# A change to a kernel

A Trainium2 kernel in Tile. Each change is traced through the code before it is run; then its result is given, and at the end why.

## The inputs

From the reference program:

~~~python
kernel_name = 'mk_xattn_seq_d4_seqx_r4_b4bd35'
~~~

The reference program's inputs, by name, type and shape:

~~~text
x: float32 [4, 512, 512]
ctx_2048: float32 [4, 512, 512]
mask_Bx1xSxS2_ff0: float32 [4, 1, 512, 512]
mask_BxS2_ik0: int32 [4, 512]
L0_xattn_Wq: float32 [512, 512]
L0_xattn_bq: float32 [512]
L0_xattn_Wk: float32 [512, 128]
L0_xattn_bk: float32 [128]
L0_xattn_Wv: float32 [512, 128]
L0_xattn_bv: float32 [128]
L0_xattn_Wo: float32 [512, 512]
L0_xattn_bo: float32 [512]
L0_xattn_gamma: float32 [512]
L0_xattn_beta: float32 [512]
L1_xattn_ln1_w: float32 [512]
L1_xattn_ln1_b: float32 [512]
L1_xattn_ln2_w: float32 [512]
L1_xattn_ln2_b: float32 [512]
L1_xattn_maa_x: float32 [512]
L1_xattn_maa_w: float32 [512]
L1_xattn_maa_k: float32 [512]
L1_xattn_maa_v: float32 [512]
L1_xattn_maa_r: float32 [512]
L1_xattn_maa_g: float32 [512]
L1_xattn_maa_w1: float32 [512, 160]
L1_xattn_maa_w2: float32 [5, 32, 512]
L1_xattn_time_decay: float32 [512]
L1_xattn_decay_w1: float32 [512, 64]
L1_xattn_decay_w2: float32 [64, 512]
L1_xattn_faaaa: float32 [32, 16, 1]
L1_xattn_Wr: float32 [512, 512]
L1_xattn_Wk: float32 [512, 512]
L1_xattn_Wv: float32 [512, 512]
L1_xattn_Wg: float32 [512, 512]
L1_xattn_Wo: float32 [512, 512]
L1_xattn_gn_w: float32 [512]
L1_xattn_gn_b: float32 [512]
L1_xattn_fmaa_k: float32 [512]
L1_xattn_fmaa_r: float32 [512]
L1_xattn_fWk: float32 [512, 512]
L1_xattn_fWr: float32 [512, 512]
L1_xattn_fWv: float32 [512, 512]
L2_xattn_ln1_w: float32 [512]
L2_xattn_ln1_b: float32 [512]
L2_xattn_ln2_w: float32 [512]
L2_xattn_ln2_b: float32 [512]
L2_xattn_maa_x: float32 [512]
L2_xattn_maa_w1: float32 [512, 160]
L2_xattn_maa_w2: float32 [5, 32, 512]
L2_xattn_maa_stack: float32 [5, 512]
L2_xattn_time_decay: float32 [512]
L2_xattn_decay_w1: float32 [512, 64]
L2_xattn_decay_w2: float32 [64, 512]
L2_xattn_faaaa: float32 [32, 16]
L2_xattn_Wr: float32 [512, 512]
L2_xattn_Wk: float32 [512, 512]
L2_xattn_Wv: float32 [512, 512]
L2_xattn_Wg: float32 [512, 512]
L2_xattn_Wo: float32 [512, 512]
L2_xattn_gn_w: float32 [512]
L2_xattn_gn_b: float32 [512]
L2_xattn_ffn_maa_k: float32 [512]
L2_xattn_ffn_maa_r: float32 [512]
L2_xattn_ffn_Wk: float32 [512, 512]
L2_xattn_ffn_Wr: float32 [512, 512]
L2_xattn_ffn_Wv: float32 [512, 512]
L3_xattn_q_w: float32 [512, 512]
L3_xattn_q_b: float32 [512]
L3_xattn_kv_w: float32 [512, 1024]
L3_xattn_kv_b: float32 [1024]
L3_xattn_out_w: float32 [512, 512]
L3_xattn_out_b: float32 [512]
L3_xattn_postnorm_w: float32 [512]
L3_xattn_mlp_w1: float32 [512, 2048]
L3_xattn_mlp_b1: float32 [2048]
L3_xattn_mlp_w2: float32 [2048, 512]
L3_xattn_mlp_b2: float32 [512]
~~~

## The kernel

This version passes the check below. Parts that the changes do not touch are left out, as marked.

~~~python
from contextlib import ExitStack
import concourse.bass as bass
import concourse.tile as tile
from concourse import mybir
from concourse._compat import with_exitstack
from concourse.masks import make_identity
F32 = mybir.dt.float32
I32 = mybir.dt.int32
AF = mybir.ActivationFunctionType
ALU = mybir.AluOpType
AX = mybir.AxisListType
PSUM = bass.MemoryType.PSUM
P = 128
B, L, C = 4, 512, 512
# ... lines 15 to 21 stand in the diff
    0, 1, 6, 7, 8, 9, 10, 11, 12, 13, 14,
)
@with_exitstack
def tile_xattn_rwkv_perceiver(ctx: ExitStack, tc: tile.TileContext, t: dict, out: bass.AP):
    nc = tc.nc
    const = ctx.enter_context(tc.tile_pool(name="const", bufs=1))
    xpool = ctx.enter_context(tc.tile_pool(name="xres", bufs=1))
    wpool = ctx.enter_context(tc.tile_pool(name="w", bufs=NW))
    ident = const.tile([P, P], F32, name="ident")
    make_identity(nc, ident)
    mhalf = const.tile([P, P], F32, name="mhalf")
    nc.gpsimd.memset(mhalf, -0.5)
    def group_mask(n, name):
        g = P // n
        m = const.tile([P, n], F32, name=name)
        nc.gpsimd.memset(m, 1.0)
        nc.gpsimd.affine_select(
            out=m, in_=m, compare_op=ALU.is_ge, fill=0.0, base=0, pattern=[[-g, n]], channel_multiplier=1
        )
        nc.gpsimd.affine_select(
            out=m, in_=m, compare_op=ALU.is_ge, fill=0.0, base=g - 1, pattern=[[g, n]], channel_multiplier=-1
        )
        return m
    mask16 = group_mask(8, "mask16")
    mask32 = group_mask(4, "mask32")
    xn = [[xpool.tile([P, C], F32, name=f"x_{b}_{lt}") for lt in range(LT)] for b in range(B)]
    def load_w(src, name):
        w = wpool.tile([P, KC, C], F32, tag="w", name=name)
        nc.sync.dma_start(w, src.rearrange("(k p) n -> p k n", p=P))
        return w
    def row_bcast(pool, src, n, name):
        r = pool.tile([P, n], F32, name=name)
        nc.sync.dma_start(r, src[None, :].to_broadcast([P, n]))
        return r
    def mm(ps, pairs):
        for i, (lhsT, rhs) in enumerate(pairs):
            nc.tensor.matmul(ps, lhsT, rhs, start=(i == 0), stop=(i == len(pairs) - 1))
    def inv_sqrt(pool, var, n, scale, eps, tag):
        r = pool.tile([P, n], F32, tag=tag, name=tag)
        nc.vector.tensor_scalar(r, var, scale, eps, ALU.mult, ALU.add)
        nc.gpsimd.tensor_tensor(r, r, mhalf[:, :n], ALU.pow)
        return r
    def layer_norm(pool, tiles, eps, dst):
        n = len(tiles)
        mv = pool.tile([P, n, 2], F32, tag="ln_mv", name="ln_mv")
        for i, x in enumerate(tiles):
            st = pool.tile([P, 6], F32, tag="ln_st", name="ln_st", bufs=2)
            nc.vector.bn_stats(st, x)
            nc.vector.bn_aggr(mv[:, i, :], st)
        rstd = inv_sqrt(pool, mv[:, :, 1], n, 1.0, eps, "ln_rs")
        for i, x in enumerate(tiles):
            nc.vector.tensor_scalar(dst[i], x, mv[:, i, 0:1], rstd[:, i : i + 1], ALU.subtract, ALU.mult)
    def layer0():
        NG, NKV, HD = 4, 8, 16
        NR = 4
        with (
            tc.tile_pool(name="l0c", bufs=1) as cp,
            tc.tile_pool(name="l0b", bufs=2) as bp,
            tc.tile_pool(name="l0s", bufs=2) as sp,
            tc.tile_pool(name="l0ps", bufs=4, space=PSUM) as ps_s,
            tc.tile_pool(name="l0pt", bufs=3, space=PSUM) as ps_t,
            tc.tile_pool(name="l0po", bufs=1, space=PSUM) as ps_o,
        ):
            wk = cp.tile([P, KC, P], F32, name="wk")
# ... lines 86 to 116 left out
                vp = d["vp"] = bp.tile([P, LT, NKV, 2 * HD], F32, tag="vp", name="vp")
# ... lines 118 to 199 left out
            def outputs(u, po):
                b, g, a, _ = u
                d = st[b]
                o1 = sp.tile([P, L], F32, tag="o1", name="o1")
                nc.scalar.copy(o1, po)
                if d["o2"] is None:
                    d["o2"] = sp.tile([P, LT, NR, 2, NG, HD], F32, tag="o2", name="o2", bufs=1)
                pn = ps_t.tile([P, LT, NR, 2 * HD], F32, tag="t", name="pn")
                for lt in range(LT):
                    nc.tensor.transpose(
                        pn[:, lt].rearrange("p r d -> p (r d)"), o1[:, lt * P : (lt + 1) * P], ident
                    )
                rs = sp.tile([P, LT, NR], F32, tag="rs", name="rs")
                nc.vector.reciprocal(rs, pn[:, :, :, HD])
                for lt in range(LT):
                    nc.vector.tensor_tensor(
                        d["o2"][:, lt, :, a, g, :],
                        pn[:, lt, :, :HD],
                        rs[:, lt, :, None].to_broadcast([P, NR, HD]),
                        ALU.mult,
                    )
            def finish(b, lt):
# ... lines 222 to 227 left out
                pp = ps_s.tile([P, C], F32, tag="s", name="pp")
# ... lines 229 to 235 left out
            units = [(b, g, a, lt) for b in range(B) for g in range(NG) for a in range(2) for lt in range(LT)]
# ... lines 237 to 242 left out
            for i in range(len(units) + 10):
                if i < len(units):
                    b, n = divmod(i, NU)
                    if n == 0:
                        next(steps[b])
                    if n >= NU - 9 and b + 1 < B:
                        if b + 1 not in steps:
                            steps[b + 1] = prep(b + 1)
                        if n >= NU - 9 and n < NU - 3:
                            next(steps[b + 1])
                    new = scores(units[i])
                for f in todo.pop(i, []):
                    f()
                if 0 < i <= len(units):
                    u = units[i - 1]
# ... lines 258 to 260 left out
                    if u[3] == LT - 1:
                        po = ps_o.tile([P, L], F32, tag="o", name="po")
                        todo.setdefault(i + 1, []).append(lambda u=u, aT=aT, po=po: values(u, aT, po, (0, 1)))
                        todo.setdefault(i + 2, []).append(lambda u=u, aT=aT, po=po: values(u, aT, po, (2, 3)))
                        todo.setdefault(i + 3, []).append(lambda u=u, po=po: outputs(u, po))
                        if u[1:3] == (NG - 1, 1):
                            for lt in range(LT):
                                todo.setdefault(i + 4 + lt, []).append(lambda b=u[0], lt=lt: finish(b, lt))
                scs = new
    def attn_out(sp, ps_m, po, rs, d):
        o1 = sp.tile([P, KC, P], F32, tag="o1", name="o1")
        nc.scalar.copy(o1, po)
        pn = ps_m.tile([P, C], F32, tag="m", name="pn")
        for k in range(KC):
            nc.tensor.transpose(pn[:, k * P : (k + 1) * P], o1[:, k, :], ident)
        o2 = sp.tile([P, C // d, d], F32, tag="o2", name="o2")
        nc.vector.tensor_tensor(
            o2,
            pn.rearrange("p (h d) -> p h d", d=d),
            rs[:, :, None].to_broadcast([P, C // d, d]),
            ALU.mult,
        )
        o2f = o2.rearrange("p h d -> p (h d)")
        pt = ps_m.tile([P, KC, P], F32, tag="m", name="pt2")
        for k in range(KC):
            nc.tensor.transpose(pt[:, k, :], o2f[:, k * P : (k + 1) * P], ident)
# ... lines 287 to 537 stand in the diff
        with tc.tile_pool(name="l3o", bufs=1) as op:
            nT = [op.tile([P, KC, L], F32, name=f"nT_{b}") for b in range(B)]
            b1 = op.tile([P, 4 * KC], F32, name="b1")
            nc.sync.dma_start(b1, t["L3_b1"])
            b2 = row_bcast(op, t["L3_b2"], C, "b2")
            with (
                tc.tile_pool(name="l3c", bufs=1) as cp,
                tc.tile_pool(name="l3b", bufs=1) as bp,
                tc.tile_pool(name="l3s", bufs=2) as sp,
                tc.tile_pool(name="l3ps", bufs=2, space=PSUM) as ps_s,
                tc.tile_pool(name="l3pt", bufs=1, space=PSUM) as ps_t,
                tc.tile_pool(name="l3po", bufs=1, space=PSUM) as ps_o,
                tc.tile_pool(name="l3pm", bufs=1, space=PSUM) as ps_m,
            ):
                cols = cp.tile([P, KC, 3], F32, name="cols3")
                nc.sync.dma_start(cols, t["L3_cols"].rearrange("(k p) v -> p k v", p=P))
                nc.vector.tensor_scalar(cols[:, :, 0], cols[:, :, 0], -1.0 / HD, None, ALU.mult)
                vb = row_bcast(cp, t["L3_vb"], C, "vb")
                ob = row_bcast(cp, t["L3_ob"], C, "ob")
                wq = load_w(t["L3_Wq"], "l3_wq")
                wk = load_w(t["L3_Wk"], "l3_wk")
                wv = load_w(t["L3_Wv"], "l3_wv")
                wo = load_w(t["L3_Wo"], "l3_wo")
                for b in range(B):
# ... lines 562 to 565 left out
                    nc.sync.dma_start(mi, t["mask3"][b : b + 1, :].to_broadcast([P, L]))
                    nc.vector.tensor_scalar(nm[:, :L], mi, 0.0, 1e30, ALU.is_equal, ALU.mult)
                    nc.gpsimd.memset(nm[:, L:], 0.0)
                    xT = bp.tile([P, KC, L], F32, tag="xT", name="xT")
                    for k in range(KC):
                        pt = ps_s.tile([P, N], F32, tag="s", name="ptx")
                        for i in range(LT):
                            nc.tensor.transpose(
                                pt[:, i * P : (i + 1) * P], xn[b][i][:, k * P : (k + 1) * P], ident
                            )
                        nc.scalar.copy(xT[:, k, :], pt[:, :L])
# ... lines 577 to 593 left out
                    for i in range(0, NB, 2):
                        src = cT if i < LT else xT
# ... lines 596 to 608 left out
                    for lt in range(LT):
# ... lines 610 to 620 left out
                        for h in range(NH):
# ... lines 622 to 638 left out
                            pt = ps_t.tile([P, NB, P], F32, tag="t", name="pt")
# ... lines 640 to 644 left out
                            for j in range(NB):
                                nc.tensor.matmul(
# ... lines 647 to 651 left out
                                    tile_position=(0, 32 * i),
                                )
                        rs = sp.tile([P, NH], F32, tag="rs", name="rs")
                        nc.vector.reciprocal(rs, sm)
                        y = attn_out(sp, ps_m, po, rs, HD)
                        pm = ps_m.tile([P, C], F32, tag="m", name="pout")
                        mm(pm, [(y[:, k, :], wo[:, k, :]) for k in range(KC)])
                        ao = sp.tile([P, C], F32, tag="o2", name="ao")
                        x = xn[b][lt]
                        nc.vector.tensor_tensor(ao, pm, ob, ALU.add)
                        nc.vector.tensor_tensor(ao, ao, x, ALU.add)
                        sq = sp.tile([P, C], F32, tag="o1", name="sq")
                        ss = sp.tile([P, 1], F32, tag="ss", name="ss")
                        nc.scalar.activation(sq, ao, AF.Square, accum_out=ss)
                        rstd = inv_sqrt(sp, ss, 1, 1.0 / C, 1e-6, "rms")
                        nc.vector.tensor_scalar(ao, ao, rstd, None, ALU.mult)
                        pt = ps_m.tile([P, KC, P], F32, tag="m", name="ptn")
                        for k in range(KC):
                            nc.tensor.transpose(pt[:, k, :], ao[:, k * P : (k + 1) * P], ident)
                        for k in range(KC):
                            nc.vector.tensor_scalar(
                                nT[b][:, k, ls], pt[:, k, :], cols[:, k, 2:3], None, ALU.mult
                            )
            with (
                tc.tile_pool(name="l3h", bufs=2) as hp,
                tc.tile_pool(name="l3p1", bufs=4, space=PSUM) as p1,
                tc.tile_pool(name="l3p2", bufs=4, space=PSUM) as p2,
            ):
                for b in range(B):
                    for lt in range(LT):
                        nc.gpsimd.tensor_tensor(xn[b][lt], xn[b][lt], b2, ALU.add)
                for j in range(4):
                    m1 = load_w(t["L3_W1"][:, j * C : (j + 1) * C], f"l3_m1_{j}")
                    m2 = load_w(t["L3_W2"][j * C : (j + 1) * C, :], f"l3_m2_{j}")
                    for b in range(B):
                        hT = hp.tile([P, KC, L], F32, tag="hT", name="hT")
                        for m in range(KC):
                            pm = p1.tile([P, L], F32, tag="h", name="ph")
                            mm(pm, [(m1[:, k, m * P : (m + 1) * P], nT[b][:, k, :]) for k in range(KC)])
                            i = j * KC + m
                            nc.scalar.activation(hT[:, m, :], pm, AF.Gelu_apprx_tanh, bias=b1[:, i : i + 1])
                        for lt in range(LT):
                            pm = p2.tile([P, C], F32, tag="o", name="po2")
                            mm(pm, [(hT[:, k, lt * P : (lt + 1) * P], m2[:, k, :]) for k in range(KC)])
                            nc.vector.tensor_tensor(xn[b][lt], pm, xn[b][lt], ALU.add)
# ... lines 697 to 705 stand in the diff
    o = {}
    x, ctx = a["x"], a["ctx_2048"]
    o["x"], o["ctx"] = x, ctx
    o["xT"] = x.reshape(B * L, C).T
    o["ctxT"] = ctx.reshape(B * L, C).T
    o["stT"] = ctx[:, :2, :].transpose(2, 0, 1)
    o["mask0"] = a["mask_Bx1xSxS2_ff0"]
    o["mask3"] = a["mask_BxS2_ik0"]
    p = "L0_xattn_"
    o["L0_Wq"] = a[p + "Wq"].reshape(C, 8, 4, 16).transpose(0, 2, 1, 3).reshape(C, C)
    o["L0_bq"] = a[p + "bq"].reshape(8, 4, 16).transpose(0, 2, 1).reshape(P, 4)
    for n in ("Wk", "Wv", "Wo", "bk", "bv", "bo", "gamma", "beta"):
        o["L0_" + n] = a[p + n]
    for li in (1, 2):
        p, n = f"L{li}_xattn_", f"L{li}_"
        if li == 1:
            maa = [a[p + "maa_" + c] for c in "wkvrg"]
        else:
            maa = list(a[p + "maa_stack"])
        fm = "fmaa_" if li == 1 else "ffn_maa_"
        vecs = [a[p + "maa_x"], *maa, a[p + "time_decay"], a[p + "ln1_w"], a[p + "ln1_b"], a[p + "gn_w"], a[p + "gn_b"]]
        vecs += [a[p + "ln2_w"], a[p + "ln2_b"], a[p + fm + "k"], a[p + fm + "r"]]
        o[n + "vec"] = np.stack(vecs, axis=1)
        for w in ("maa_w1", "maa_w2", "decay_w1", "decay_w2"):
            o[n + w] = a[p + w]
        o[n + "u"] = a[p + "faaaa"].reshape(32, HS)
        for w in "rkvgo":
            o[n + "W" + w] = a[p + "W" + w].T
        for w in "krv":
            o[n + "fW" + w] = a[p + ("fW" if li == 1 else "ffn_W") + w].T
    p = "L3_xattn_"
    kv, kb = a[p + "kv_w"].reshape(C, C, 2), a[p + "kv_b"].reshape(C, 2)
    o["L3_Wq"], o["L3_Wo"] = a[p + "q_w"], a[p + "out_w"]
    o["L3_Wk"], o["L3_Wv"] = kv[:, :, 0], kv[:, :, 1]
# ... lines 740 to 758 left out
~~~

## The check

Each version is built for the chip and then run in the instruction-level simulator with its race detector on. The run must end, and the outputs must be finite and agree with the reference within bounds. A version can fail by a data race, a semaphore race, a deadlock, NaN or inf, wrong values, a read of memory that it has not written, or a refusal by the build. The simulator fills memory that was never written with NaN and refuses most reads of bytes that still belong to an earlier tile. Tile gives a tile its slot at its first write; tiles of one tag take their slots in the order in which the code first writes them, while other ready work may be reordered; a deadlock over slots is found when the kernel is built.

## Change 1, to the kernel above

~~~diff
--- before.py
+++ after.py
@@ -15,7 +15,9 @@
 KC = C // P
 LT = L // P
 HS = 16
-TS = 64
+TS = 256
+NMIX = 4
+NSIDE = 4
 NW = 4
 NVEC = 15
 (V_MAAX, V_MAA, V_DECAY, V_LN1W, V_LN1B, V_GNW, V_GNB, V_LN2W, V_LN2B, V_FK, V_FR) = (
@@ -287,251 +289,384 @@
         y = sp.tile([P, KC, P], F32, tag="o1", name="o3")
         nc.scalar.copy(y, pt)
         return y
-    def recurrent(li, lp, order):
-        n = f"L{li}_"
-        vec = lp.tile([P, KC, NVEC], F32, tag="vec", name=n + "vec")
-        nc.sync.dma_start(vec, t[n + "vec"].rearrange("(k p) v -> p k v", p=P))
-        w1 = lp.tile([P, KC, 2 * P], F32, tag="w1", name=n + "w1")
-        nc.gpsimd.memset(w1[:, :, 160:], 0.0)
-        nc.sync.dma_start(w1[:, :, :160], t[n + "maa_w1"].rearrange("(k p) n -> p k n", p=P))
-        w2 = lp.tile([P, 5, C], F32, tag="w2", name=n + "w2")
-        nc.gpsimd.memset(w2, 0.0)
-        for f in range(5):
-            r = 32 * (f % 4)
-            nc.sync.dma_start(w2[r : r + 32, f, :], t[n + "maa_w2"][f])
-        dw1 = lp.tile([P, KC, P], F32, tag="dw1", name=n + "dw1")
-        nc.gpsimd.memset(dw1[:, :, 64:], 0.0)
-        nc.sync.dma_start(dw1[:, :, :64], t[n + "decay_w1"].rearrange("(k p) n -> p k n", p=P))
-        dw2 = lp.tile([P, C], F32, tag="dw2", name=n + "dw2")
-        nc.gpsimd.memset(dw2, 0.0)
-        nc.sync.dma_start(dw2[:64, :], t[n + "decay_w2"])
-        u = lp.tile([P, HS], F32, tag="u", name=n + "u")
-        S = lp.tile([P, HS, HS], F32, tag="S", name=n + "S")
-        stT = lp.tile([P, KC, B, 2], F32, tag="stT", name=n + "stT")
-        nc.sync.dma_start(stT, t["stT"].rearrange("(k p) b r -> p k b r", p=P))
-        for b in range(B):
-            nc.sync.dma_start(u[32 * b : 32 * b + 32, :], t[n + "u"])
-            nc.sync.dma_start(
-                S[32 * b : 32 * b + 32].rearrange("h s t -> h (s t)"),
-                t["ctx"][b, 2 : 2 + HS, :].rearrange("s (q f) -> (s q) f", f=HS * HS),
-            )
-        wm = {}
-        for x in "kvrg":
-            wm[x] = load_w(t[n + "W" + x], n + "w" + x)
-        wo = lp.tile([P, KC, C], F32, tag="wo", name=n + "wo")
-        nc.sync.dma_start(wo, t[n + "Wo"].rearrange("(k p) n -> p k n", p=P))
-        def col(k, i):
-            return vec[:, k, i : i + 1]
-        def norm_transposed(sp, pp, tiles, z, dst, wi, bi):
-            layer_norm(sp, tiles, 1e-5, z)
-            for k in range(KC):
-                pt = pp.tile([P, 4, P], F32, tag="p", name="pt")
-                for i in range(4):
-                    nc.tensor.transpose(pt[:, i, :], z[i][:, k * P : (k + 1) * P], ident)
-                src = pt if len(dst[k].shape) == 3 else pt.rearrange("p a b -> p (a b)")
-                nc.scalar.activation(dst[k], src, AF.Identity, bias=col(k, bi), scale=col(k, wi))
-        def mixes(mp, sp, pp, xa, l0):
-            ls = slice(l0, l0 + TS)
-            NT = B * TS
-            xav = xa.rearrange("p k b l -> p (k b) l")
-            cur = xav[:, :, l0 + 1 : l0 + 1 + TS]
-            def flat(a):
-                return a.rearrange("p k b l -> p k (b l)")
-            sx = mp.tile([P, KC, B, TS], F32, tag="sx", name="sx")
-            nc.vector.tensor_tensor(sx.rearrange("p k b l -> p (k b) l"), xav[:, :, ls], cur, ALU.subtract)
-            sxf = flat(sx)
-            mix = mp.tile([P, KC, B, TS], F32, tag="mix", name="mix", bufs=3)
-            for k in range(KC):
-                nc.vector.scalar_tensor_tensor(
-                    mix[:, k], sx[:, k], col(k, V_MAAX), xa[:, k, :, l0 + 1 : l0 + 1 + TS], ALU.mult, ALU.add
-                )
-            mixf = flat(mix)
-            tt = []
-            for m in range(2):
-                pm = pp.tile([P, NT], F32, tag="p", name="pm")
-                mm(pm, [(w1[:, k, m * P : (m + 1) * P], mixf[:, k, :]) for k in range(KC)])
-                th = sp.tile([P, NT], F32, tag="tt", name="th", bufs=4)
-                nc.scalar.activation(th, pm, AF.Tanh)
-                tt.append(th)
-            bh = {}
-            for what in "wkvrg":
-                f = order.index(what)
-                mix = mp.tile([P, KC, B, TS], F32, tag="mix", name="mix", bufs=3)
-                mixf = flat(mix)
-                for k in range(KC):
-                    pm = pp.tile([P, NT], F32, tag="p", name="pm")
-                    nc.tensor.matmul(pm, w2[:, f, k * P : (k + 1) * P], tt[f // 4], start=True, stop=True)
-                    nc.vector.scalar_tensor_tensor(
-                        mixf[:, k, :], pm, col(k, V_MAA + f), sxf[:, k, :], ALU.add, ALU.mult
-                    )
-                mv = mix.rearrange("p k b l -> p (k b) l")
-                nc.vector.tensor_tensor(mv, mv, cur, ALU.add)
-                if what == "g":
-                    gT = mp.tile([P, KC, NT], F32, tag="g", name="gT", bufs=2)
-                    for m in range(KC):
-                        pm = pp.tile([P, NT], F32, tag="p", name="pm")
-                        mm(pm, [(wm["g"][:, k, m * P : (m + 1) * P], mixf[:, k, :]) for k in range(KC)])
-                        nc.scalar.activation(gT[:, m, :], pm, AF.Silu)
-                    continue
-                if what == "w":
-                    pm = pp.tile([P, NT], F32, tag="p", name="pm")
-                    mm(pm, [(dw1[:, k, :], mixf[:, k, :]) for k in range(KC)])
-                    td = sp.tile([P, NT], F32, tag="tt", name="td", bufs=4)
-                    nc.scalar.activation(td, pm, AF.Tanh)
-                bh[what] = mp.tile([P, HS, TS], F32, tag="bh_" + what, name="bh_" + what, bufs=2)
-                for m in range(KC):
-                    pm = pp.tile([P, NT], F32, tag="p", name="pm")
-                    st = sp.tile([P, NT], F32, tag="st", name="st", bufs=4)
-                    if what == "w":
-                        nc.tensor.matmul(pm, dw2[:, m * P : (m + 1) * P], td, start=True, stop=True)
-                        nc.scalar.activation(st, pm, AF.Exp, bias=col(m, V_DECAY))
-                    else:
-                        mm(pm, [(wm[what][:, k, m * P : (m + 1) * P], mixf[:, k, :]) for k in range(KC)])
-                        nc.scalar.copy(st, pm)
-                    for b in range(B):
-                        r = 32 * b + 8 * m
-                        nc.sync.dma_start(bh[what][r : r + 8, :, :], st[:, b * TS : (b + 1) * TS])
-            return bh, gT
-        def scan(mp, sp, py, W, bh, gT, l0, yT):
-            ls = slice(l0, l0 + TS)
-            NT = B * TS
-            r_, k_, v_, e_ = bh["r"], bh["k"], bh["v"], bh["w"]
-            full = [P, HS, TS]
-            y = mp.tile(full, F32, tag="y", name="y", bufs=2)
-            nc.vector.tensor_tensor(y, k_, u[:, :, None].to_broadcast(full), ALU.mult)
-            nc.vector.tensor_tensor(y, y, r_, ALU.mult)
-            al = sp.tile([P, TS], F32, tag="gn", name="al", bufs=4)
-            nc.vector.tensor_reduce(al, y.rearrange("p s l -> p l s"), AX.X, ALU.add)
-            nc.vector.tensor_tensor(y, v_, al[:, None, :].to_broadcast(full), ALU.mult)
-            pyt = py.tile(full, F32, tag="y", name="pyt")
-            for s in range(HS):
-                w_ = W[s % 2]
-                nc.scalar.activation(w_[:, :, 1:], e_[:, s : s + 1, :].to_broadcast(full), AF.Exp, scale=-1.0)
-                kv = mp.tile([P, HS, TS + 1], F32, tag="kv", name="kv", bufs=3)
-                nc.gpsimd.tensor_copy(kv[:, :, 0], S[:, s, :])
-                nc.vector.tensor_tensor(kv[:, :, 1:], v_, k_[:, s : s + 1, :].to_broadcast(full), ALU.mult)
-                kvf = kv.rearrange("p t l -> p (t l)")
-                nc.vector.tensor_tensor_scan(kvf, w_.rearrange("p t l -> p (t l)"), kvf, 0.0, ALU.mult, ALU.add)
-                nc.gpsimd.tensor_copy(S[:, s, :], kv[:, :, TS])
-                nc.vector.tensor_tensor(
-                    kv[:, :, :TS], kv[:, :, :TS], r_[:, s : s + 1, :].to_broadcast(full), ALU.mult
-                )
-                for a in range(0, HS, C // TS):
-                    nc.tensor.matmul(
-                        pyt[:, a : a + C // TS, :],
-                        ident,
-                        kv[:, a : a + C // TS, :TS],
-                        start=(s == 0),
-                        stop=(s == HS - 1),
-                    )
-            nc.vector.tensor_tensor(y, pyt, y, ALU.add)
-            mean = sp.tile([P, TS], F32, tag="gn", name="mean", bufs=4)
-            nc.vector.tensor_reduce(mean, y.rearrange("p s l -> p l s"), AX.X, ALU.add)
-            nc.vector.tensor_scalar(mean, mean, 1.0 / HS, None, ALU.mult)
-            nc.vector.tensor_tensor(y, y, mean[:, None, :].to_broadcast(full), ALU.subtract)
-            sq = mp.tile([P, HS, TS + 1], F32, tag="kv", name="sq", bufs=3)
-            nc.scalar.activation(sq[:, :, :TS], y, AF.Square)
-            var = sp.tile([P, TS], F32, tag="gn", name="var", bufs=4)
-            nc.vector.tensor_reduce(var, sq[:, :, :TS].rearrange("p s l -> p l s"), AX.X, ALU.add)
-            rstd = inv_sqrt(sp, var, TS, 1.0 / HS, 1e-5, "gn_rs")
-            nc.vector.tensor_tensor(y, y, rstd[:, None, :].to_broadcast(full), ALU.mult)
-            yc = mp.tile([P, KC, NT], F32, tag="yc", name="yc")
-            for m in range(KC):
-                for b in range(B):
-                    r = 32 * b + 8 * m
-                    nc.sync.dma_start(yc[:, m, b * TS : (b + 1) * TS], y[r : r + 8, :, :])
-                nc.scalar.activation(yc[:, m, :], yc[:, m, :], AF.Identity, bias=col(m, V_GNB), scale=col(m, V_GNW))
-            nc.vector.tensor_tensor(
-                yT.rearrange("p k b l -> p (k b) l")[:, :, ls],
-                yc.rearrange("p k (b l) -> p (k b) l", b=B),
-                gT.rearrange("p k (b l) -> p (k b) l", b=B),
-                ALU.mult,
-            )
+    def recurrent():
+        NI = 4
+        NT = TS // P
+        units = [(li, b, hf) for li in (1, 2) for b in range(B) for hf in range(L // TS)]
+        orders = {1: "wkvrg", 2: "kwvrg"}
         with (
-            tc.tile_pool(name=n + "m", bufs=1) as mp,
-            tc.tile_pool(name=n + "s", bufs=2) as sp,
-            tc.tile_pool(name=n + "pp", bufs=4, space=PSUM) as pp,
-            tc.tile_pool(name=n + "py", bufs=2, space=PSUM) as py,
+            tc.tile_pool(name="rl", bufs=1) as lp,
+            tc.tile_pool(name="rm", bufs=2) as mp,
+            tc.tile_pool(name="rs", bufs=2) as sp,
+            tc.tile_pool(name="rpv", bufs=1, space=PSUM) as pvr,
+            tc.tile_pool(name="rpy", bufs=1, space=PSUM) as pyp,
+            tc.tile_pool(name="rpp", bufs=3, space=PSUM) as pp,
         ):
-            W = [mp.tile([P, HS, TS + 1], F32, tag=f"W{i}", name=f"W{i}") for i in range(2)]
+            k32 = group_mask(32, "k32")
+            ksel = lp.tile([P, 4, 32], F32, name="ksel")
+            nc.vector.tensor_copy(ksel, k32[:, None, :].to_broadcast([P, 4, 32]))
+            kself = ksel.rearrange("p a h -> p (a h)")
+            g32 = lp.tile([P, 32], F32, name="g32")
+            nc.vector.tensor_reduce(g32, ident.rearrange("p (a h) -> p h a", a=4), AX.X, ALU.add)
+            gm32 = lp.tile([P, 32], F32, name="gm32")
+            nc.vector.tensor_scalar(gm32, g32, 1.0 / HS, None, ALU.mult)
+            vsel = lp.tile([P, 32, 4], F32, name="vsel")
+            nc.vector.tensor_copy(vsel, g32[:, :, None].to_broadcast([P, 32, 4]))
+            vself = vsel.rearrange("p h a -> p (h a)")
+            gsel = lp.tile([P, 4, 32], F32, name="gsel")
+            nc.vector.tensor_copy(gsel, g32[:, None, :].to_broadcast([P, 4, 32]))
+            gself = gsel.rearrange("p a h -> p (a h)")
+            gmean = lp.tile([P, P], F32, name="gmean")
+            nc.vector.tensor_scalar(gmean, gself, 1.0 / HS, None, ALU.mult)
+            W = [lp.tile([P, 8, TS + 1], F32, name=f"W{i}") for i in range(2)]
             for w_ in W:
                 nc.gpsimd.memset(w_[:, :, 0:1], 0.0)
-            prev = stT[:, :, :, 1]
-            NS = P // TS
-            xa = yT = made = None
-            for i in range(LT * NS + 1):
-                c, sub = divmod(i, NS)
-                last, made = made, None
-                if i < LT * NS:
-                    if sub == 0:
-                        xa = mp.tile([P, KC, B, P + 1], F32, tag="xa", name="xa")
-                        nc.vector.tensor_copy(xa[:, :, :, 0], prev)
-                        z2 = [mp.tile([P, 2, C], F32, tag="mix", name="z", bufs=3) for _ in range(2)]
-                        norm_transposed(
-                            sp,
-                            pp,
-                            [xn[b][c] for b in range(B)],
-                            [z2[b // 2][:, b % 2, :] for b in range(B)],
-                            [xa[:, k, :, 1:] for k in range(KC)],
-                            V_LN1W,
-                            V_LN1B,
-                        )
-                        if c < LT - 1:
-                            prev = mp.tile([P, KC, B], F32, tag="prev", name="prev", bufs=2)
-                            nc.vector.tensor_copy(prev, xa[:, :, :, P])
-                    made = mixes(mp, sp, pp, xa, sub * TS)
-                if last is None:
-                    continue
-                c, sub = divmod(i - 1, NS)
-                if sub == 0:
-                    yT = mp.tile([P, KC, B, P], F32, tag="yT", name="yT")
-                scan(mp, sp, py, W, *last, sub * TS, yT)
-                if sub == NS - 1:
-                    for b in range(B):
-                        pm = pp.tile([P, C], F32, tag="p", name="pm")
-                        mm(pm, [(yT[:, k, b, :], wo[:, k, :]) for k in range(KC)])
-                        nc.vector.tensor_tensor(xn[b][c], pm, xn[b][c], ALU.add)
-        with (
-            tc.tile_pool(name=n + "fm", bufs=2) as mp,
-            tc.tile_pool(name=n + "fs", bufs=2) as sp,
-            tc.tile_pool(name=n + "fp", bufs=6, space=PSUM) as pp,
-        ):
-            fk = load_w(t[n + "fWk"], n + "fk")
-            fr = load_w(t[n + "fWr"], n + "fr")
-            fv = load_w(t[n + "fWv"], n + "fv")
-            for b in range(B):
-                xc = mp.tile([P, KC, L + 1], F32, tag="xc", name="xc")
-                nc.vector.tensor_copy(xc[:, :, 0], stT[:, :, b, 0])
-                z = mp.tile([P, LT, C], F32, tag="xk", name="z")
-                norm_transposed(sp, pp, xn[b], [z[:, i, :] for i in range(LT)], [xc[:, k, 1:] for k in range(KC)], V_LN2W, V_LN2B)
-                sx = mp.tile([P, KC, L], F32, tag="sxc", name="sxc", bufs=1)
-                nc.vector.tensor_tensor(sx, xc[:, :, :L], xc[:, :, 1:], ALU.subtract)
-                xk = mp.tile([P, KC, L], F32, tag="xk", name="xk")
-                xr = mp.tile([P, KC, L], F32, tag="xr", name="xr")
+            rp = lp.tile([P, TS], F32, name="rp")
+            nc.gpsimd.memset(rp, 0.0)
+            stT = lp.tile([P, KC, B, 2], F32, name="stT")
+            nc.sync.dma_start(stT, t["stT"].rearrange("(k p) b r -> p k b r", p=P))
+            small = {}
+            def load_small(li):
+                n = f"L{li}_"
+                d = small[li] = {}
+                vec = d["vec"] = lp.tile([P, KC, NVEC], F32, tag="vec", name=n + "vec", bufs=2)
+                nc.sync.dma_start(vec, t[n + "vec"].rearrange("(k p) v -> p k v", p=P))
+                vk = d["vk"] = lp.tile([P, NI, NVEC], F32, tag="veck", name=n + "veck", bufs=2)
+                nc.sync.dma_start(vk, t[n + "vec"].rearrange("(p i) v -> p i v", i=NI))
+                u = d["u"] = lp.tile([P, NI], F32, tag="u", name=n + "u", bufs=2)
+                nc.sync.dma_start(u, t[n + "u"].rearrange("h (a i) -> (h a) i", i=NI))
+                vp = lp.tile([P, NI, NVEC], F32, tag="vecp", name=n + "vecp", bufs=1)
+                for a in range(4):
+                    nc.sync.dma_start(
+                        vp[32 * a : 32 * a + 32], t[n + "vec"].rearrange("(h a i) v -> a h i v", a=4, i=NI)[a]
+                    )
+                gn = d["gn"] = lp.tile([P, NI, 2], F32, tag="gnv", name=n + "gn", bufs=2)
+                nc.vector.tensor_scalar(gn, vp[:, :, V_GNW : V_GNB + 1], 0.5, None, ALU.mult)
+                w1 = d["w1"] = lp.tile([P, KC, 160], F32, tag="w1", name=n + "w1")
+                nc.sync.dma_start(w1, t[n + "maa_w1"].rearrange("(k p) n -> p k n", p=P))
+                w2 = d["w2"] = lp.tile([P, 2, C], F32, tag="w2", name=n + "w2")
+                nc.sync.dma_start(w2[:, 0, :], t[n + "maa_w2"][0:4].rearrange("f d c -> (f d) c"))
+                nc.sync.dma_start(w2[:32, 1, :], t[n + "maa_w2"][4])
+                dw1 = d["dw1"] = lp.tile([P, KC, 2, 64], F32, tag="dw1", name=n + "dw1")
+                dw2 = d["dw2"] = lp.tile([P, C], F32, tag="dw2", name=n + "dw2")
+                for a in range(2):
+                    nc.sync.dma_start(dw1[:, :, a, :], t[n + "decay_w1"].rearrange("(k p) n -> p k n", p=P))
+                    nc.sync.dma_start(dw2[64 * a : 64 * a + 64, :], t[n + "decay_w2"])
+            def perm(w, i):
+                return w.rearrange("p (m i) -> p i m", i=NI)[:, i]
+            def flat(a):
+                return a.rearrange("p a l -> p (a l)")
+            def normed(z, tiles, vec, xa, wi, bi):
+                layer_norm(sp, tiles, 1e-5, z)
+                yield
+                for k in range(0, KC, 2):
+                    pt = pp.tile([P, 2, NT, P], F32, tag="p", name="ptn")
+                    for a in range(2):
+                        for i in range(NT):
+                            nc.tensor.transpose(pt[:, a, i, :], z[i][:, (k + a) * P : (k + a + 1) * P], ident)
+                    for a in range(2):
+                        nc.scalar.activation(
+                            xa[:, k + a, 1:],
+                            pt[:, a].rearrange("p i l -> p (i l)"),
+                            AF.Identity,
+                            bias=vec[:, k + a, bi : bi + 1],
+                            scale=vec[:, k + a, wi : wi + 1],
+                        )
+                yield
+            st = {}
+            def mixes(q):
+                li, b, hf = units[q]
+                n = f"L{li}_"
+                if li not in small:
+                    load_small(li)
+                c = small[li]
+                vec, order = c["vec"], orders[li]
+                d = st[q] = {}
+                xa = mp.tile([P, KC, TS + 1], F32, tag="xa", name="xa")
+                nc.scalar.copy(xa[:, :, 0], stT[:, :, b, 1] if hf == 0 else st[q - 1]["last"])
+                zt = mp.tile([P, NT, C], F32, tag="mix", name="z", bufs=NMIX)
+                z = [zt[:, i, :] for i in range(NT)]
+                yield from normed(z, xn[b][hf * NT : (hf + 1) * NT], vec, xa, V_LN1W, V_LN1B)
+                last = d["last"] = sp.tile([P, KC], F32, tag="last", name="last")
+                nc.scalar.copy(last, xa[:, :, TS])
+                cur = xa[:, :, 1:]
+                sx = mp.tile([P, KC, TS], F32, tag="sx", name="sx")
+                nc.vector.tensor_tensor(sx, xa[:, :, :TS], cur, ALU.subtract)
+                mix = mp.tile([P, KC, TS], F32, tag="mix", name="mixx", bufs=NMIX)
                 for k in range(KC):
                     nc.vector.scalar_tensor_tensor(
-                        xk[:, k, :], sx[:, k, :], col(k, V_FK), xc[:, k, 1:], ALU.mult, ALU.add
-                    )
-                for k in range(KC):
+                        mix[:, k], sx[:, k], vec[:, k, V_MAAX : V_MAAX + 1], cur[:, k], ALU.mult, ALU.add
+                    )
+                yield
+                th = sp.tile([P, 2, TS], F32, tag="th", name="th")
+                for m, r in ((0, P), (1, 32)):
+                    pm = pp.tile([P, TS], F32, tag="p", name="pm")
+                    mm(pm[:r], [(c["w1"][:, k, m * P : m * P + r], mix[:, k, :]) for k in range(KC)])
+                    nc.scalar.activation(th[:r, m, :], pm[:r], AF.Tanh)
+                yield
+                made = {}
+                for pair in ("wk", "vr", "g"):
+                    ms = {x: mp.tile([P, KC, TS], F32, tag="mix", name="mix_" + x, bufs=NMIX) for x in pair}
+                    for k in range(0, KC, 2):
+                        pms = {x: pp.tile([P, 2, TS], F32, tag="p", name="pmm") for x in pair}
+                        for a in range(2):
+                            for x in pair:
+                                f = order.index(x)
+                                r = 32 * (f % 4)
+                                nc.tensor.matmul(
+                                    pms[x][:, a, :],
+                                    c["w2"][r : r + 32, f // 4, (k + a) * P : (k + a + 1) * P],
+                                    th[r : r + 32, f // 4, :],
+                                    start=True,
+                                    stop=True,
+                                    tile_position=(r, 0),
+                                )
+                        for x in pair:
+                            i = V_MAA + order.index(x)
+                            for a in range(2):
+                                nc.scalar.activation(
+                                    ms[x][:, k + a, :], pms[x][:, a, :], AF.Identity, bias=vec[:, k + a, i : i + 1]
+                                )
+                    for x in pair:
+                        nc.vector.tensor_tensor(ms[x], ms[x], sx, ALU.mult)
+                        nc.gpsimd.tensor_tensor(ms[x], ms[x], cur, ALU.add)
+                    yield
+                    for x in pair:
+                        dst = mp.tile([P, NI, TS], F32, tag="o_" + x, name="o_" + x)
+                        d[x] = dst
+                        if x == "w":
+                            pm = pp.tile([P, TS], F32, tag="p", name="pm")
+                            mm(pm, [(c["dw1"][:, k].rearrange("p a n -> p (a n)"), ms[x][:, k, :]) for k in range(KC)])
+                            td = sp.tile([P, TS], F32, tag="td", name="td")
+                            nc.scalar.activation(td, pm, AF.Tanh)
+                            pw = [pp.tile([P, 2, TS], F32, tag="p", name="pw") for _ in range(2)]
+                            for i in range(NI):
+                                r = 64 * (i % 2)
+                                nc.tensor.matmul(
+                                    pw[i % 2][:, i // 2, :],
+                                    perm(c["dw2"][r : r + 64], i),
+                                    td[r : r + 64],
+                                    start=True,
+                                    stop=True,
+                                    tile_position=(r, 0),
+                                )
+                            for i in range(NI):
+                                nc.scalar.activation(
+                                    dst[:, i, :],
+                                    pw[i % 2][:, i // 2, :],
+                                    AF.Exp,
+                                    bias=c["vk"][:, i, V_DECAY : V_DECAY + 1],
+                                )
+                        else:
+                            wx = load_w(t[n + "W" + x], n + "w" + x)
+                            for i in range(0, NI, 2):
+                                pm = pp.tile([P, 2, TS], F32, tag="p", name="pm")
+                                for a in range(2):
+                                    if x in "kr":
+                                        mm(pm[:, a, :], [(perm(wx[:, k], i + a), ms[x][:, k, :]) for k in range(KC)])
+                                        continue
+                                    for k in range(KC):
+                                        for j in range(4):
+                                            nc.tensor.matmul(
+                                                pm[32 * j : 32 * j + 32, a, :],
+                                                wx[:, k].rearrange("p (h j i) -> p j i h", j=4, i=NI)[:, j, i + a],
+                                                ms[x][:, k, :],
+                                                start=(k == 0),
+                                                stop=(k == KC - 1),
+                                                tile_position=(0, 32 * j),
+                                            )
+                                if x == "g":
+                                    nc.scalar.activation(dst[:, i : i + 2, :], pm, AF.Tanh, scale=0.5)
+                                    nc.vector.scalar_tensor_tensor(
+                                        flat(dst[:, i : i + 2, :]), flat(dst[:, i : i + 2, :]), 1.0, flat(pm), ALU.add, ALU.mult
+                                    )
+                                else:
+                                    nc.scalar.copy(dst[:, i : i + 2, :], pm)
+                                yield
+                        yield
+                ruk = mp.tile([P, NI, TS], F32, tag="mix", name="ruk", bufs=NMIX)
+                for i in range(NI):
                     nc.vector.scalar_tensor_tensor(
-                        xr[:, k, :], sx[:, k, :], col(k, V_FR), xc[:, k, 1:], ALU.mult, ALU.add
-                    )
-                kk = mp.tile([P, KC, L], F32, tag="kk", name="kk")
-                for m in range(KC):
-                    pm = pp.tile([P, L], F32, tag="p", name="pm")
-                    mm(pm, [(fk[:, k, m * P : (m + 1) * P], xk[:, k, :]) for k in range(KC)])
-                    nc.scalar.activation(kk[:, m, :], pm, AF.Relu)
-                    nc.vector.tensor_tensor(kk[:, m, :], kk[:, m, :], kk[:, m, :], ALU.mult)
-                for lt in range(LT):
+                        ruk[:, i], d["r"][:, i], c["u"][:, i : i + 1], d["k"][:, i], ALU.mult, ALU.mult
+                    )
+                al = pp.tile([P, TS], F32, tag="p", name="al")
+                mm(al, [(kself, ruk[:, i, :]) for i in range(NI)])
+                y = d["y"] = mp.tile([P, NI, TS], F32, tag="y", name="y")
+                nc.vector.tensor_tensor(y, d["v"], al[:, None, :].to_broadcast([P, NI, TS]), ALU.mult)
+                if hf == 0:
+                    S = d["S"] = sp.tile([P, NI, HS], F32, tag="S", name="S")
+                    nc.sync.dma_start(
+                        S.rearrange("p s t -> p (s t)"),
+                        t["ctx"][b, 2 : 2 + HS, :].rearrange("s (q f) -> (s q) f", f=NI * HS),
+                    )
+                yield
+            def scans(q):
+                li, b, hf = units[q]
+                d = st[q]
+                if hf:
+                    d["S"] = st[q - 1]["S"]
+                S = d["S"].rearrange("p i (q e f) -> p i e q f", e=2, f=2)
+                for e in range(2):
+                    vr = pvr.tile([P, 4, 2, TS], F32, tag="vr", name="vr")
+                    for a in range(4):
+                        rs = slice(32 * a, 32 * a + 32)
+                        nc.tensor.matmul(
+                            vr[:, a].rearrange("p f l -> p (f l)"),
+                            vself[rs],
+                            flat(d["v"][rs, 2 * e : 2 * e + 2, :]),
+                            start=True,
+                            stop=True,
+                            tile_position=(32 * a, 0),
+                        )
+                    py = pyp.tile([P, 2, TS], F32, tag="y", name="py")
+                    for i in range(NI):
+                        w_ = W[i % 2]
+                        full = [P, 8, TS]
+                        nc.scalar.activation(
+                            w_[:, :, 1:], d["w"][:, i : i + 1, :].to_broadcast(full), AF.Exp, scale=-1.0
+                        )
+                        kv = mp.tile([P, 8, TS + 1], F32, tag="kv", name="kv")
+                        kv4 = kv.rearrange("p (q f) l -> p q f l", f=2)
+                        nc.scalar.copy(kv4[:, :, :, 0], S[:, i, e])
+                        nc.vector.tensor_tensor(
+                            kv[:, :, 1:],
+                            vr.rearrange("p q f l -> p (q f) l"),
+                            d["k"][:, i : i + 1, :].to_broadcast(full),
+                            ALU.mult,
+                        )
+                        nc.vector.tensor_tensor_scan(flat(kv), flat(w_), flat(kv), 0.0, ALU.mult, ALU.add)
+                        if hf == 0:
+                            nc.scalar.copy(S[:, i, e], kv4[:, :, :, TS])
+                        nc.vector.tensor_tensor(
+                            kv[:, :, :TS], kv[:, :, :TS], d["r"][:, i : i + 1, :].to_broadcast(full), ALU.mult
+                        )
+                        for a in range(4):
+                            nc.tensor.matmul(
+                                py[32 * a : 32 * a + 32],
+                                k32,
+                                kv[:, 2 * a : 2 * a + 2, :TS],
+                                start=(i == 0),
+                                stop=(i == NI - 1),
+                                tile_position=(0, 32 * a),
+                            )
+                        yield
+                    ye = d["y"][:, 2 * e : 2 * e + 2, :]
+                    nc.vector.tensor_tensor(ye, py, ye, ALU.add)
+            def outputs(q):
+                li, b, hf = units[q]
+                n = f"L{li}_"
+                c, d = small[li], st[q]
+                y = d["y"]
+                NQ = TS // 4
+                full = [P, NI, TS]
+                mean = pp.tile([P, TS], F32, tag="p", name="mean")
+                mm(mean, [(gmean, y[:, i, :]) for i in range(NI)])
+                nc.vector.tensor_tensor(y, y, mean[:, None, :].to_broadcast(full), ALU.subtract)
+                sq = mp.tile(full, F32, tag="mix", name="sq", bufs=NMIX)
+                nc.scalar.activation(sq, y, AF.Square)
+                yield
+                var = pp.tile([P, NQ], F32, tag="p", name="var")
+                for i in range(NI):
+                    for a in range(4):
+                        nc.tensor.matmul(
+                            var[32 * a : 32 * a + 32],
+                            gm32,
+                            sq[:, i, NQ * a : NQ * a + NQ],
+                            start=(i == 0),
+                            stop=(i == NI - 1),
+                            tile_position=(0, 32 * a),
+                        )
+                rstd = inv_sqrt(sp, var, NQ, 1.0, 1e-5, "gn_rs")
+                yield
+                for a in range(4):
+                    rs = slice(32 * a, 32 * a + 32)
+                    nc.scalar.copy(rp[rs, NQ * a : NQ * a + NQ], rstd[rs])
+                bc = pp.tile([P, TS], F32, tag="p", name="bc")
+                mm(bc, [(gself, rp)])
+                nc.vector.tensor_tensor(y, y, bc[:, None, :].to_broadcast(full), ALU.mult)
+                yield
+                for i in range(NI):
+                    nc.scalar.activation(
+                        y[:, i, :], y[:, i, :], AF.Identity, bias=c["gn"][:, i, 1:2], scale=c["gn"][:, i, 0:1]
+                    )
+                nc.gpsimd.tensor_tensor(y, y, d["g"], ALU.mult)
+                yield
+                wo = wpool.tile([P, NI, C], F32, tag="w", name=n + "wo")
+                for a in range(4):
+                    nc.sync.dma_start(
+                        wo[32 * a : 32 * a + 32], t[n + "Wo"].rearrange("(h a i) n -> a h i n", a=4, i=NI)[a]
+                    )
+                for lt in range(NT):
+                    x = xn[b][hf * NT + lt]
+                    pm = pp.tile([P, C], F32, tag="p", name="pm")
+                    mm(pm, [(y[:, i, lt * P : (lt + 1) * P], wo[:, i, :]) for i in range(NI)])
+                    nc.vector.tensor_tensor(x, pm, x, ALU.add)
+                    yield
+            def channels(q):
+                li, b, hf = units[q]
+                n = f"L{li}_"
+                vec, d = small[li]["vec"], st[q]
+                xs = xn[b][hf * NT : (hf + 1) * NT]
+                xc = mp.tile([P, KC, TS + 1], F32, tag="xa", name="xc")
+                nc.scalar.copy(xc[:, :, 0], stT[:, :, b, 0] if hf == 0 else st[q - 1]["lastc"])
+                zt = mp.tile([P, NT, C], F32, tag="mix", name="z", bufs=NMIX)
+                z = [zt[:, i, :] for i in range(NT)]
+                yield from normed(z, xs, vec, xc, V_LN2W, V_LN2B)
+                last = d["lastc"] = sp.tile([P, KC], F32, tag="lastc", name="lastc")
+                nc.scalar.copy(last, xc[:, :, TS])
+                cur = xc[:, :, 1:]
+                sx = mp.tile([P, KC, TS], F32, tag="sx", name="sxc")
+                nc.vector.tensor_tensor(sx, xc[:, :, :TS], cur, ALU.subtract)
+                xk = mp.tile([P, KC, TS], F32, tag="mix", name="xk", bufs=NMIX)
+                xr = mp.tile([P, KC, TS], F32, tag="mix", name="xr", bufs=NMIX)
+                for dst, i in ((xk, V_FK), (xr, V_FR)):
+                    for k in range(KC):
+                        nc.vector.scalar_tensor_tensor(
+                            dst[:, k], sx[:, k], vec[:, k, i : i + 1], cur[:, k], ALU.mult, ALU.add
+                        )
+                yield
+                kk = mp.tile([P, KC, TS], F32, tag="mix", name="kk", bufs=NMIX)
+                fk = load_w(t[n + "fWk"], n + "fk")
+                for m in range(0, KC, 2):
+                    pm = pp.tile([P, 2, TS], F32, tag="p", name="pm")
+                    for a in range(2):
+                        mm(pm[:, a, :], [(fk[:, k, (m + a) * P : (m + a + 1) * P], xk[:, k, :]) for k in range(KC)])
+                    nc.scalar.activation(kk[:, m : m + 2, :], pm, AF.Relu, scale=0.5)
+                    nc.vector.tensor_tensor(kk[:, m : m + 2, :], pm, kk[:, m : m + 2, :], ALU.mult)
+                    yield
+                fr = load_w(t[n + "fWr"], n + "fr")
+                fv = load_w(t[n + "fWv"], n + "fv")
+                for lt in range(NT):
                     ls = slice(lt * P, (lt + 1) * P)
                     pr = pp.tile([P, C], F32, tag="p", name="pr")
                     mm(pr, [(xr[:, k, ls], fr[:, k, :]) for k in range(KC)])
                     rr = sp.tile([P, C], F32, tag="rr", name="rr")
-                    nc.scalar.activation(rr, pr, AF.Sigmoid)
+                    nc.scalar.activation(rr, pr, AF.Tanh, scale=0.5)
                     pv = pp.tile([P, C], F32, tag="p", name="pv")
                     mm(pv, [(kk[:, k, ls], fv[:, k, :]) for k in range(KC)])
-                    nc.vector.tensor_tensor(rr, pv, rr, ALU.mult)
-                    nc.gpsimd.tensor_tensor(xn[b][lt], xn[b][lt], rr, ALU.add)
+                    nc.vector.scalar_tensor_tensor(rr, rr, 1.0, pv, ALU.add, ALU.mult)
+                    nc.gpsimd.tensor_tensor(xs[lt], xs[lt], rr, ALU.add)
+                    yield
+            def chain(*gens):
+                for g in gens:
+                    yield from g
+            def run(g):
+                for _ in g:
+                    pass
+            run(mixes(0))
+            nq = len(units)
+            for q in range(nq + 1):
+                side = []
+                if q + 1 < nq:
+                    side.append(mixes(q + 1))
+                if q >= 1:
+                    side += [outputs(q - 1), channels(q - 1)]
+                side = chain(*side)
+                if q < nq:
+                    for _ in scans(q):
+                        for _ in range(NSIDE):
+                            next(side, None)
+                run(side)
     def layer3():
         NH, HD, N = 16, 32, 2 * L
         NB = N // P
@@ -697,9 +832,7 @@
                             if j == 3:
                                 nc.sync.dma_start(out[b, lt * P : (lt + 1) * P, :], xn[b][lt])
     layer0()
-    with tc.tile_pool(name="lay", bufs=1) as lp:
-        recurrent(1, lp, "wkvrg")
-        recurrent(2, lp, "kwvrg")
+    recurrent()
     layer3()
 def _layout(a):
     import numpy as np
~~~

### Trace

1. The diff, in order.
 - Constants: `TS` goes from 64 to 256, and `NMIX = 4`, `NSIDE = 4` are new.
 - The per-layer `recurrent(li, lp, order)` becomes one `recurrent()` over 16 units (li, b, hf). New pools are `rl`, `rm` (bufs=2), `rs` (bufs=2) and the PSUM pools `rpv` 1, `rpy` 1, `rpp` 3.
 - Set-up: selector matrices, `W`, `rp`, `stT`, `load_small`.
 - Generators, with their main tags: `mixes` (xa, mix, sx, th, p, w, o_w/k/v/r/g, y), `scans` (vr, y in PSUM, kv), `outputs` (mix, p, w), `channels` (xa, mix, sx, p, w).
 - Driver: `side` chains three generators beside `scans(q)`.
 - Call site: two calls become `recurrent()`.

2. PSUM space. `vr` is [P,4,2,256] F32 = 8192 bytes = 4 banks. `py` is 2048 bytes = 1 bank. Tag `p` has a maximum tile of 2048 bytes, times 3 = 3 banks. The total is 8 of 8 banks, so it fits. Each `vr[:, a]` matmul writes 512 fp32, exactly one bank.

3. SBUF space, bytes per partition with 32-byte padding.
 - const: 512+512+32+32+128 = 1216.
 - xres: 16×2048 = 32768. w: 4×8192 = 32768.
 - rl: selectors 2304, W 16448, rp 1024, stT 128, vec 512, veck 512, u 64, vecp 256, gnv 64, w1 2560, w2 4096, dw1 2048, dw2 2048 = 32064.
 - rm: xa 8256, sx 8192, mix 16384, five o_ tags 40960, y 8192, kv 16448 = 98432.
 - rs: small tags 320, th 4096, td 2048, S 512, gn_rs 512, rr 4096 = 11584.
 - The sum is 208832. The Trainium skill's SBUF page leaves about 208 KiB on trn2, so about 4,000 bytes remain. It fits.

4. Do row tiles collide in one bank? For `vr`, row tiles a = 0..3 each write their own bank. For `pms[x]`, each x has one r and its own tile. For `pw`, i % 2 chooses both the row tile and the PSUM tile. The Trainium skill's PSUM page forbids different row tiles in one bank at once; none share one here. For `py`, `var` and the v projection, each column tile has its own quadrant, and within a quadrant each group ends before the next `start=True` group (a = 0 finishes before a = 1). That closes.

5. Operands. `inv_sqrt(sp, var, ...)` reads PSUM on VectorE and writes SBUF `r`; the GpSimd `pow` then reads only SBUF. GpSimd adds and multiplies use `ms`, `cur`, `y`, `d["g"]`, `xs[lt]`, `rr`, all SBUF. Each VectorE instruction has at most one PSUM tensor (`flat(pm)`, `py`, `vr`, `al`). `rp` is cleared by memset and later written only in its diagonal blocks, the same blocks each time. `th[:32, 1]` is written before f = 4 reads rows 0..31. These close.

6. Slots of the per-unit tiles. `d[x]` uses `tag="o_" + x` in `rm`, hence 2 slots; `d["y"]` uses tag `y`, 2 slots. `run(mixes(0))` fills the first of each. At q = 0, `side` holds only `mixes(1)`, which fills the second. At q = 1, `side = [mixes(2), outputs(0), channels(0)]`, in that order. `mixes(2)` asks for a third `o_g` and a third `y`.

7. Question: are the first ones free by then? Last readers for unit 0:
 - `d["w"]`, `d["k"]`, `d["r"]` and `d["v"]` are last read in `scans(0)` or `mixes(0)`, issued at q = 0 or before. Those slots free.
 - `d["g"]`: `nc.gpsimd.tensor_tensor(y, y, d["g"], ALU.mult)` in `outputs(0)`.
 - `d["y"]`: the output matmuls in `outputs(0)`.
 `chain` exhausts `mixes(2)` before it begins `outputs(0)`, so both readers come later in code than the third tile's first write. The third `o_g` and `y` must wait for `outputs(0)`. Reordering might let `outputs(0)` go ahead, since its data depend only on `scans(0)`. This needs a further test for a shared slot.

8. Trace of tag `p`, 3 slots, from the g part of `mixes(2)`. The tiles of this tag are first written in code order:
 - pm(i=0): its matmuls complete from `ms["g"]` and `wx`. Its reader `nc.scalar.activation(dst[:, i : i + 2, :], pm, AF.Tanh, scale=0.5)` is the first write of `o_g(2)`, so it waits for `o_g(0)`. pm(i=0) is held.
 - pm(i=2): its reader writes the same `dst`, which has no slot yet. It is held.
 - `al`: `mm(al, ...)` needs only `ruk` from r, u, k of unit 2, so it takes the third slot. Its reader writes `y(2)`, which waits for `y(0)`. It is held.
 - Next in code for this tag is `mean` of `outputs(0)`: `mean = pp.tile([P, TS], F32, tag="p", name="mean")`. No slot is free.

9. Following the waits round. `mean(0)` needs a `p` slot. The three holders are pm(0), pm(2) and `al`. The pm tiles need `o_g(0)` released, which needs `outputs(0)`'s multiplication by `d["g"]`. That multiplication takes `y` after the subtraction of `mean`. `al` needs `y(0)` released, which needs the same generator's later matmuls. So `mean(0)` waits on itself through tags `p`, `o_g` and `y`.

10. Does reordering open the ring? `mean` cannot be first written ahead of pm(0), pm(2) and `al`, because one tag's first writes keep code order. If `al` were delayed, `mean` would only be delayed behind it. The `scans(1)` instructions interleave, but use tags vr, `y` in `rpy` and kv, and read units 0 and 1 data; they release neither `o_g(0)` nor the SBUF `y(0)`. `NSIDE` changes only where the side instructions sit among the scans, not their order.

11. Remaining places. Tag `mix`: `channels` keeps xk, xr, kk live together, with z finished early, which is 3 or 4 of 4 slots. `kv` has 2 slots and ends each trip with the `py` matmuls, so it cycles. Tag `w` loads have readers soon after them. `W[i % 2]` keeps its zeroed column 0, since the Exp writes only `1:`. None of these fails earlier.

12. Weighing. Space and operand rules close. The ring of step 9 exists on every schedule, arises at q = 1 with `mixes(2)` ahead of `outputs(0)`, and involves only tile slots, so the build should meet it before any value is computed. The forecast is a deadlock over slots.

Verdict before the run: it deadlocks (chance of passing: 4 in 100).

### Result

The version deadlocked.

~~~text
DeadlockException: Deadlock detected!
Tile L2_w1_12123 (needed by I-12124, InstDMACopy from kernel.py::346) is waiting for a slot of tag 'w1' of pool 'rl' (bufs=1); all of that tag's slots are held by L1_w1_7755.
Tile L2_w2_12125 (needed by I-12126, InstDMACopy from kernel.py::348) is waiting for a slot of tag 'w2' of pool 'rl' (bufs=1); all of that tag's slots are held by L1_w2_7757.
Tile L2_dw1_12128 (needed by I-12130, InstDMACopy from kernel.py::353) is waiting for a slot of tag 'dw1' of pool 'rl' (bufs=1); all of that tag's slots are held by L1_dw1_7760.
Tile L2_dw2_12129 (needed by I-12131, InstDMACopy from kernel.py::354) is waiting for a slot of tag 'dw2' of pool 'rl' (bufs=1); all of that tag's slots are held by L1_dw2_7761.
Tile o_g_8856 (needed by I-8892, InstActivation from kernel.py::479) is waiting for a slot of tag 'o_g' (without tag= or offset=, a tile's tag is its name) of pool 'rm' (bufs=2); all of that tag's slots are held by o_g_8017, o_g_8423.
Tile mean_8953 (needed by I-8954, InstMatmult from kernel.py::60) is waiting for a slot of tag 'p' of pool 'rpp' (bufs=3); all of that tag's slots are held by al_8944, pm_8859, pm_8894.
Tile L1_wk_9255 (needed by I-9256, InstDMACopy from kernel.py::52) is waiting for a slot of tag 'w' of pool 'w' (bufs=4); all of that tag's slots are held by L1_fk_9074, L1_fr_9099, L1_fv_9101, L1_wo_9003.
Tile y_8949 (needed by I-8950, InstTensorTensor from kernel.py::495) is waiting for a slot of tag 'y' (without tag= or offset=, a tile's tag is its name) of pool 'rm' (bufs=2); all of that tag's slots are held by y_8100, y_8517.
Tile S_11319 (needed by I-11320, InstDMACopy from kernel.py::498) is waiting for a slot of tag 'S' (without tag= or offset=, a tile's tag is its name) of pool 'rs' (bufs=2); all of that tag's slots are held by S_10135, S_8951.
[cut]
~~~

## Trying a fix

Steps 6 to 10 found it: `mean_8953` waits on `al_8944`, `pm_8859`, `pm_8894`; those wait behind `y_8949` and `o_g_8856`, whose holders need `outputs(0)`. The message is cut. `outputs` must precede `mixes`; a third `o_g` and `y` buffer would need 16384 bytes, with about 4,000 left.

~~~diff
--- before.py
+++ after.py
@@ -658,8 +658,8 @@
             for q in range(nq + 1):
                 side = []
+                if q >= 1:
+                    side += [outputs(q - 1), channels(q - 1)]
                 if q + 1 < nq:
                     side.append(mixes(q + 1))
-                if q >= 1:
-                    side += [outputs(q - 1), channels(q - 1)]
                 side = chain(*side)
                 if q < nq:
~~~

In code order, `outputs(q - 1)` now ends its uses of `o_g` and `y` before `mixes(q + 1)` writes a third of either. The `p`, `mix` and `w` holders are then all spent in order. No buffer grows. `mixes(8)` reads rows that `channels(0)` updated at q = 1, so layer 2 still sees finished data. The risk left is a wrong value or build refusal in the rewritten arithmetic that the deadlock hid; recounting the layouts shows none. Chance of passing: 85 in 100.

The patched version passed the check.

The pass confirms that the reordered `side` frees the ring and that the rewritten arithmetic agrees with the reference in the simulator; the patched version was not run on a chip. The patch cures the fault. The figure of 16384 bytes is wrong: one `o_g` tile and one `y` tile are [P, 4, 256] F32, 4096 bytes each, so a third of both needs 8192 bytes, which is still more than the roughly 4,000 left. "`outputs` must precede `mixes`" is too wide: by the slot argument it is enough that `outputs(q - 1)` stands ahead of the g part of `mixes(q + 1)`. Moving `channels` too gives up the place of `mixes(q + 1)` ahead of it in tags `p`, `mix` and `w`.

## Why change 1 failed

The deciding rule is in the check's text: tiles of one tag are first written in code order. A consumer that itself needs a slot of the shared tag, and is placed after a producer that has filled that tag, cannot slip ahead to free what that producer waits for, although other ready work may be reordered. In the starting kernel at most two units' `gT` were live, matching its bufs=2, since the scan that read the older one followed directly.

On a chip. The build stops while the instructions are being ordered, so no program exists and nothing reaches a chip.

The trace in hindsight. The forecast was right, and by the real cause. Steps 7 to 10 decided it: the chain order, the three undrained `p` tiles, and the fixed first-write order within a tag.

Recounted, the SBUF total is 208832 bytes with about 4,000 left, and PSUM takes 4 + 1 + 3 = 8 banks. The patched version differs only in the order of `side` and passes, so the space fits and the values agree in the simulator; that no two row tiles share a bank rests on the reading of the code in step 4.

To carry over. When generators are chained so that a later unit's producer runs before an earlier unit's consumer, count the live tiles per tag against bufs. Then check whether the consumer itself needs a slot of a tag, here `p`, that the blocked producer has filled.
